# A change to a kernel

A Trainium2 kernel in Tile for eight cores. Each change is traced through the code before it is run; then its result is given, and at the end why.

## The inputs

From the reference program:

~~~python
kernel_name = 'mk_audio_tower_d1_tok_audfeat512_r4_a30714'
~~~

The reference program's inputs, by name, type and shape, before any split over the cores:

~~~text
x: bfloat16 [64, 375, 128]
L0_tok_W: bfloat16 [128, 2048]
L0_tok_b: bfloat16 [128]
L0_attn_w_qkv: bfloat16 [128, 384]
L0_attn_w_out: bfloat16 [128, 128]
L0_attn_b_out: bfloat16 [128]
L0_ffn_w1: bfloat16 [64, 128, 256]
L0_ffn_b1: bfloat16 [64, 256]
L0_ffn_w2: bfloat16 [64, 256, 128]
L0_ffn_b2: bfloat16 [64, 128]
L0_ffn_router_w: bfloat16 [128, 64]
L0_ffn_router_b: bfloat16 [64]
~~~

## The kernel

This version passes the check below.

~~~python
import numpy as np
import ml_dtypes
from concourse import mybir
BF = mybir.dt.bfloat16
F32 = mybir.dt.float32
AF = mybir.ActivationFunctionType
OP = mybir.AluOpType
AX = mybir.AxisListType
NP = 4
NT = 46
TOK = 368
E = 64
H = 256
D = 128
def input_shard_spec():
    return {"x": (("core_a", "core_b", "hbm"), None, None)}
def _consts():
    bf = ml_dtypes.bfloat16
    ident = np.eye(128, dtype=np.float32)
    kmask = np.zeros((128, 8, NT), np.float32)
    for h in range(8):
        kmask[16 * h:16 * h + 16, h, :] = 0.25
    vmask = np.zeros((128, 34), np.float32)
    vmask[0:46, 0:16] = 1.0
    vmask[46:92, 16:32] = 1.0
    vmask[0:46, 32] = 1.0
    vmask[46:92, 33] = 1.0
    sel = np.eye(128, dtype=np.float32)
    sel[127, :] = -1.0
    sel[:, 127] = 0.0
    allc = np.concatenate([ident, sel, kmask.reshape(128, -1), vmask], axis=1)
    return allc.astype(bf)
def kernel(tc, ins, outs):
    nc = tc.nc
    x, out = ins["x"], outs[0]
    ctab = nc.inline_tensor(_consts(), name="ctab")
    NC_ = 256 + 8 * NT + 34
    NEV = 16
    ET = mybir.EngineType
    GT = 184
    CE = 16
    dcomb = [nc.dram_tensor(f"dcomb{g}", [E, GT], BF) for g in range(2)]
    with tc.sbuf_pool(name="big", bufs=1) as big, tc.sbuf_pool(name="wk", bufs=2) as wk, \
            tc.manual_schedule(engines={ET.PE, ET.Activation, ET.DVE, ET.Pool}):
        cst = big.tile([128, NC_], BF, name="cst")
        ident = cst[:, 0:128]
        sel = cst[:, 128:256]
        kmask = cst[:, 256:256 + 8 * NT]
        vmask = cst[:, 256 + 8 * NT:NC_]
        X = big.tile([96, NP, 8, 128], BF, name="X")
        xT = [big.tile([128, 1032], BF, name=f"xT{j}") for j in range(NP)]
        xTv = [t[:, 0:1024].rearrange("d (r s m) -> d r s m", r=8, s=2) for t in xT]
        xf = x[:, :, :].flatten().rearrange("(r d) -> r d", d=128)
        Wsb = big.tile([128, 2048], BF, name="Wsb")
        wqkv = big.tile([128, 384], BF, name="wqkv")
        wout = big.tile([128, 128], BF, name="wout")
        brow = big.tile([1, 2, 128], BF, name="brow")
        rw = big.tile([128, E], BF, name="rw")
        rbrow = big.tile([1, E], BF, name="rbrow")
        rlast = big.tile([1, E], BF, name="rlast")
        b2sb = big.tile([E, D], BF, name="b2sb")
        w1 = big.tile([128, E, H], BF, name="w1")
        w2 = big.tile([128, E, 2, D], BF, name="w2")
        w1d, w2d, b1d = ins["L0_ffn_w1"], ins["L0_ffn_w2"], ins["L0_ffn_b1"]
        def xrows(b, n):
            return xf[375 * b:375 * b + n, :].rearrange("(m r) d -> m (r d)", r=8)
        def load_x1(s, j):
            nc.sync.dma_start(out=X[48 * s:48 * s + 48, j].rearrange("m r d -> m (r d)"), in_=xrows(2 * j + s, 384))
        wz = big.tile([128, 512], BF, name="wz")
        nc.vector.memset(wz[:], 0.0)
        nc.vector.memset(X[64:96, 3, :, :], 0.0)
        nc.scalar.dma_start(out=cst[:, 0:128], in_=ctab[:, 0:128])
        nc.scalar.dma_start(out=Wsb[:, 0:1024], in_=ins["L0_tok_W"][:, 0:1024])
        nc.scalar.dma_start(out=Wsb[:, 1024:2048], in_=ins["L0_tok_W"][:, 1024:2048])
        nc.scalar.dma_start(out=cst[:, 128:NC_], in_=ctab[:, 128:NC_])
        for j in range(3):
            load_x1(0, j)
            load_x1(1, j)
        load_x1(0, 3)
        nc.sync.dma_start(out=X[48:80, 3].rearrange("m r d -> m (r d)"), in_=xrows(7, 256))
        nc.sync.dma_start(out=X[80:94, 3].rearrange("m r d -> m (r d)"),
                          in_=xf[2625 + 256:2625 + 368, :].rearrange("(m r) d -> m (r d)", r=8))
        nc.sync.dma_start(out=X[94:95, 3, 0:7].rearrange("m r d -> m (r d)"),
                          in_=xf[2625 + 368:3000, :].rearrange("(m r) d -> m (r d)", r=7))
        nc.gpsimd.dma_start(out=brow[:, 0], in_=ins["L0_tok_b"][:].unsqueeze(0))
        nc.gpsimd.dma_start(out=brow[:, 1], in_=ins["L0_attn_b_out"][:].unsqueeze(0))
        nc.gpsimd.dma_start(out=rlast[:], in_=ins["L0_ffn_router_w"][127:128, :])
        nc.gpsimd.dma_start(out=rbrow[:], in_=ins["L0_ffn_router_b"][:].unsqueeze(0))
        nc.gpsimd.dma_start(out=wqkv[:], in_=ins["L0_attn_w_qkv"][:, :])
        nc.gpsimd.dma_start(out=rw[:], in_=ins["L0_ffn_router_w"][:, :])
        nc.gpsimd.dma_start(out=wout[:], in_=ins["L0_attn_w_out"][:, :])
        nc.gpsimd.dma_start(out=b2sb[:], in_=ins["L0_ffn_b2"][:, :])
        nc.sync.dma_start(out=w1[127:128, :, :], in_=b1d[:, :].unsqueeze(0))
        lbs = {}
        NS = 5
        def load_w1r(k, eng):
            sl = slice(8 * k, 8 * k + 8)
            eng.dma_start(out=w1[0:112, sl], in_=w1d[sl, 0:112, :].rearrange("e d h -> d e h"))
            eng.dma_start(out=w1[112:127, sl], in_=w1d[sl, 112:127, :].rearrange("e d h -> d e h"))
        def load_lb(k, eng):
            sl = slice(8 * k, 8 * k + 8)
            lb = wk.tile([128, 8, H], BF, name="lb", bufs=4)
            lbs[k] = lb
            if 8 * k < NEV:
                eng.dma_start(out=lb[:], in_=w1d[sl].rearrange("e d h -> d e h"))
            else:
                eng.dma_start(out=lb[:], in_=w1d[sl, 127:128, :].rearrange("e d h -> d e h").to_broadcast([128, 8, H]))
        def load_w1(k, eng):
            if 8 * k >= NEV:
                load_w1r(k, eng)
            load_lb(k, eng)
        def load_w2(k, eng):
            sl = slice(8 * k, 8 * k + 8)
            eng.dma_start(out=w2[:, sl], in_=w2d[sl].rearrange("e (p c) d -> p e c d", c=2))
        for k in range(NS):
            load_w1(k, nc.sync)
            if k == 2:
                for q in range(3):
                    load_w2(q, nc.sync)
            elif k > 2:
                load_w2(k, nc.sync)
        load_w1r(5, nc.sync)
        nc.scalar.preload_act_table_set("natural_log_exp_and_others")
        ones = big.tile([1, 128], BF, name="ones")
        nc.vector.memset(ones[:], 1.0)
        x2 = [big.tile([128, 2, 128], BF, name=f"x2_{g}") for g in range(2)]
        eps = big.tile([128, 1], F32, name="eps")
        nc.vector.memset(eps[:], 1e-5)
        mhalf = big.tile([128, 2], F32, name="mhalf")
        nc.vector.memset(mhalf[:], -0.5)
        for j in range(NP):
            nc.vector.memset(xT[j][:, 0:1024].rearrange("d (a m) -> d a m", m=64)[:, :, 48:64], 0.0)
            nc.vector.memset(xT[j][:, 1024:1032], 0.0)
        for g in range(2):
            nc.vector.memset(x2[g][:, :, 127:128], 1.0)
        Vbd = [big.tile([92, 2, 2, 4, 34], BF, name=f"Vbd{g}") for g in range(2)]
        rwp = big.tile([128, E], BF, name="rwp")
        x2T = [big.tile([128, 2, 2, NT], BF, name=f"x2T{g}") for g in range(2)]
        hb = [big.tile([128, 2, 128], BF, name=f"hb{g}") for g in range(2)]
        WT = big.tile([128, 16, 128], BF, name="WT")
        combT = [big.tile([E, 2, 2 * NT], BF, name=f"combT{g}") for g in range(2)]
        ysb = [big.tile([128, GT], BF, name=f"ysb{g}") for g in range(2)]
        osb = [big.tile([92, 2 * D], BF, name=f"osb{g}") for g in range(2)]
        every = [big.tile([92, 8, 2 * D], BF, name=f"every{g}") for g in range(2)]
        nsub = [NEV // 4]
        nev = [0]
        def w1_sub(n=1):
            for _ in range(n):
                i = nsub[0]
                if i >= 16:
                    return
                sl = slice(4 * i, 4 * i + 4)
                nc.gpsimd.tensor_tensor(w1[0:127, sl], w1[0:127, sl], lbs[i // 2][0:127, 4 * (i % 2):4 * (i % 2) + 4],
                                        op=OP.subtract)
                nsub[0] += 1
        with tc.psum_pool(name="ph", bufs=1) as ph:
            hpt = [ph.tile([128, 512], F32, name=f"hps{g}") for g in range(2)]
            hps = [hpt[j // 2][:, 128 * (j % 2):128 * (j % 2) + 128] for j in range(NP)]
            y = hpt[0][:].rearrange("p (g t) -> p g t", g=2)[:, :, 0:GT]
            T = [dict(), dict()]
            wt = [None]
            def warm(n, w=128):
                for _ in range(n):
                    nc.tensor.matmul(wt[0][:, 0:w], wz[:, 0:128], wz[:, 0:w], start=True, stop=True,
                                     skip_group_check=True)
            pools = [None, None]
            def ptile(g, shape, dt=F32):
                return pools[g].tile(shape, dt, name="p", tag="p")
            def stats(g, nm):
                mv = wk.tile([128, 2, 2], F32, name=nm + "v", bufs=2)
                st = wk.tile([128, 2, 6], F32, name=nm + "s", bufs=2)
                for a in range(2):
                    nc.vector.bn_stats(st[:, a], hps[2 * g + a])
                for a in range(2):
                    nc.vector.bn_aggr(mv[:, a], st[:, a])
                T[g]["mv"] = mv
            def rstd(g, nm):
                r1 = wk.tile([128, 2], F32, name=nm + "m", bufs=2)
                nc.scalar.activation(r1[:], T[g]["mv"][:, :, 1], AF.Ln, bias=eps[:])
                r2 = wk.tile([128, 2], F32, name=nm + "e", bufs=2)
                nc.scalar.activation(r2[:], r1[:], AF.Exp, scale=-0.5)
                T[g]["rs"] = r2
            evq = []
            def EVm(n=1):
                for _ in range(n):
                    i = nev[0]
                    if 2 * i >= NEV:
                        return
                    pe = ptile(1, [128, 512])
                    nc.tensor.matmul(pe[:], sel, lbs[i // 4][:, 2 * (i % 4):2 * (i % 4) + 2].rearrange("p e h -> p (e h)"),
                                     start=True, stop=True)
                    evq.append((i, pe))
                    nev[0] += 1
            def EVa(n=1):
                for _ in range(n):
                    if evq:
                        i, pe = evq.pop(0)
                        nc.scalar.copy(w1[0:127, 2 * i:2 * i + 2].rearrange("p e h -> p (e h)"), pe[0:127, :])
            def EV(n=1):
                for _ in range(n):
                    EVm()
                    EVa()
            def rstd_pool(g, nm):
                r1 = wk.tile([128, 2], F32, name=nm + "m", bufs=2)
                nc.gpsimd.tensor_scalar(r1[:], T[g]["mv"][:, :, 1], 1e-5, None, op0=OP.add)
                r2 = wk.tile([128, 2], F32, name=nm + "e", bufs=2)
                nc.gpsimd.tensor_tensor(r2[:], r1[:], mhalf[:], op=OP.pow)
                T[g]["rs"] = r2
            def xpose_w(i):
                pt = ptile(0, [128, 4, 128], BF)
                Wv = Wsb[:].rearrange("e (d p) -> e p d", p=16)
                for q in range(4):
                    nc.tensor.transpose(pt[:, q], Wv[:, 4 * i + q, :], ident[:, :])
                if i % 2 == 1:
                    nc.scalar.copy(WT[:, 4 * i:4 * i + 4], pt[:])
                else:
                    nc.vector.tensor_copy(WT[:, 4 * i:4 * i + 4], pt[:])
            def s_x(j):
                g = j // 2
                pt = ptile(g, [128, 8, 96], BF)
                for r in range(8):
                    nc.tensor.transpose(pt[:, r], X[:, j, r, :], ident[0:96, 0:96])
                pv = pt[:].rearrange("d r (s m) -> d r s m", s=2)
                if j == 0:
                    nc.vector.tensor_copy(xTv[j][:, :, :, 0:48], pv)
                else:
                    nc.scalar.copy(xTv[j][:, :, :, 0:48], pv)
                nc.vector.memset(xTv[j][:, 7, :, 46:47], 0.0)
            def s_patch(j):
                if True:
                    nc.tensor.matmul(hps[j], ones[:], brow[:, 0], start=(j % 2 == 0), stop=False, skip_group_check=True)
                    for p in range(16):
                        o = 128 * (p % 8) + p // 8
                        nc.tensor.matmul(hps[j], xT[j][:, o:o + 128], WT[:, p], start=False, stop=(p == 15),
                                         skip_group_check=True)
            def s_ln1(g):
                stats(g, "a")
            def s_rs1(g):
                rstd(g, "a")
            def s_nb(g):
                nb = wk.tile([128, 1], F32, name="nb", bufs=4)
                nc.vector.scalar_tensor_tensor(nb[:], T[g]["mv"][:, 1, 0:1], -1.0, T[g]["rs"][:, 1:2], op0=OP.mult, op1=OP.mult)
                T[g]["nb"] = nb
            def norm(g, out0, out1, w):
                s_nb(g)
                nc.vector.tensor_scalar(out0, hps[2 * g][:, 0:w], T[g]["mv"][:, 0, 0:1], T[g]["rs"][:, 0:1],
                                        op0=OP.subtract, op1=OP.mult)
                nc.scalar.activation(out1, hps[2 * g + 1][:, 0:w], AF.Identity, scale=T[g]["rs"][:, 1:2], bias=T[g]["nb"][:])
            def s_st(g, a):
                if a == 0:
                    T[g]["mv"] = wk.tile([128, 2, 2], F32, name="av", bufs=2)
                    T[g]["st"] = wk.tile([128, 2, 6], F32, name="as", bufs=2)
                nc.vector.bn_stats(T[g]["st"][:, a], hps[2 * g + a])
            def s_ag(g):
                for a in range(2):
                    nc.vector.bn_aggr(T[g]["mv"][:, a], T[g]["st"][:, a])
            def s_hn(g):
                hn = wk.tile([128, 2, 128], BF, name="hn", bufs=2)
                norm(g, hn[:, 0], hn[:, 1], 128)
                T[g]["hn"] = hn
            def s_hnT(g):
                pt = ptile(g, [128, 2, 128], BF)
                for a in range(2):
                    nc.tensor.transpose(pt[:, a], T[g]["hn"][:, a], ident[:, :])
                hnT = wk.tile([128, 4, 64], BF, name="hnT", bufs=2)
                nc.scalar.copy(hnT[:].rearrange("p s n -> p (s n)"), pt[:].rearrange("p a n -> p (a n)"))
                T[g]["hnT"] = hnT
            def s_qk(g):
                hf = T[g]["hnT"][:].rearrange("p s n -> p (s n)")
                pq = ptile(g, [128, 2, 256])
                nc.tensor.matmul(pq[:, 1], wqkv[:, 128:256], hf, start=True, stop=True)
                nc.tensor.matmul(pq[:, 0], wqkv[:, 0:128], hf, start=True, stop=True)
                kT = wk.tile([128, 4, 64], BF, name="kT", bufs=2)
                nc.scalar.copy(kT[:].rearrange("p s n -> p (s n)"), pq[:, 1])
                qT = wk.tile([128, 4, 64], BF, name="qT", bufs=2)
                nc.scalar.copy(qT[:].rearrange("p s n -> p (s n)"), pq[:, 0])
                T[g].update(kT=kT, qT=qT)
            def s_hnd(g):
                hnd = wk.tile([128, 4, 2, NT], BF, name="hnd", bufs=2)
                nc.vector.tensor_copy(hnd[:], T[g]["hnT"][:, :, 0:NT].unsqueeze(2).to_broadcast([128, 4, 2, NT]))
                T[g]["hnd"] = hnd
            def s_kbd(g, a):
                if a == 0:
                    T[g]["Kbd"] = [None, None]
                Kbd = wk.tile([128, 2, 8, NT], BF, name="Kbd", bufs=4)
                nc.vector.tensor_tensor(
                    Kbd[:],
                    T[g]["kT"][:, 2 * a:2 * a + 2, 0:NT].unsqueeze(2).to_broadcast([128, 2, 8, NT]),
                    kmask.rearrange("p (h k) -> p h k", h=8).unsqueeze(1).to_broadcast([128, 2, 8, NT]), op=OP.mult)
                T[g]["Kbd"][a] = Kbd
            def s_S(g, a):
                ps = ptile(g, [128, 8, NT])
                for s in range(2):
                    nc.tensor.matmul(ps[64 * s:64 * s + 64].rearrange("p h k -> p (h k)"),
                                     T[g]["qT"][:, 2 * a + s], T[g]["Kbd"][a][:, s].rearrange("p h k -> p (h k)"),
                                     start=True, stop=True)
                T[g]["ps", a] = ps
            def s_mx(g, a):
                mx = wk.tile([128, 8], F32, name="mx", bufs=4)
                nc.vector.tensor_reduce(mx[:], T[g]["ps", a][:], op=OP.max, axis=AX.X)
                T[g]["mx", a] = mx
            def s_sub(g, a):
                sx = wk.tile([128, 8, NT], F32, name="sx", bufs=4)
                nc.vector.tensor_tensor(sx[:], T[g]["ps", a][:], T[g]["mx", a][:].unsqueeze(2).to_broadcast([128, 8, NT]),
                                        op=OP.subtract)
                T[g]["sx", a] = sx
            def s_V(g):
                pv = ptile(g, [92, 4, 128])
                for s in range(4):
                    nc.tensor.matmul(pv[:, s], T[g]["hnd"][:, s].rearrange("p a n -> p (a n)"), wqkv[:, 256:384],
                                     start=True, stop=True, skip_group_check=True)
                T[g]["pv"] = pv
            def s_Vm(g):
                pv = T[g]["pv"]
                nc.vector.tensor_tensor(
                    Vbd[g][:, :, :, :, 0:32].rearrange("p a s g c -> p (a s g) c"),
                    pv[:].rearrange("p s (g c) -> p (s g) c", c=32),
                    vmask[0:92, 0:32].unsqueeze(1).to_broadcast([92, 16, 32]), op=OP.mult)
            def s_exp(g, a):
                P = wk.tile([128, 8 * NT], BF, name="P", bufs=4)
                nc.scalar.activation(P[:], T[g]["sx", a][:].rearrange("p h k -> p (h k)"), AF.Exp)
                T[g]["P", a] = P
            def s_PT(g, a, eng):
                if a == 0:
                    T[g]["PT"] = wk.tile([92, 2, 4, 128], BF, name="PT", bufs=2)
                pp = ptile(g, [92, 4, 128], BF)
                for q in range(4):
                    nc.tensor.transpose(pp[:, q], T[g]["P", a][:, 92 * q:92 * q + 92], ident[:, :])
                if eng == "a":
                    nc.scalar.copy(T[g]["PT"][:, a], pp[:])
                else:
                    nc.vector.tensor_copy(T[g]["PT"][:, a], pp[:])
            def s_PV(g):
                po = ptile(g, [128, 2, 4, 34])
                for a in range(2):
                    for s in range(2):
                        for q in range(4):
                            nc.tensor.matmul(po[64 * s:64 * s + 64, a, q], T[g]["PT"][:, a, q, 64 * s:64 * s + 64],
                                             Vbd[g][:, a, s, q], start=True, stop=True, skip_group_check=True)
                ri = wk.tile([128, 8, 2], F32, name="ri", bufs=2)
                pog = po[:].rearrange("p a q c -> p (a q) c")
                nc.vector.reciprocal(ri[:], pog[:, :, 32:34])
                on = wk.tile([128, 2, 128], BF, name="on", bufs=2)
                nc.vector.tensor_tensor(
                    on[:].rearrange("p a (q b c) -> p (a q) b c", q=4, b=2),
                    pog[:, :, 0:32].rearrange("p g (b c) -> p g b c", b=2),
                    ri[:].unsqueeze(3).to_broadcast([128, 8, 2, 16]), op=OP.mult)
                T[g]["on"] = on
            def s_oT(g):
                pt = ptile(g, [128, 2, 128], BF)
                for a in range(2):
                    nc.tensor.transpose(pt[:, a], T[g]["on"][:, a], ident[:, :])
                oT = wk.tile([128, 2, 128], BF, name="oT", bufs=2)
                nc.scalar.copy(oT[:], pt[:])
                T[g]["oT"] = oT
            def s_bo(g):
                for a in range(2):
                    nc.tensor.matmul(hps[2 * g + a], ones[:], brow[:, 1], start=False, stop=False, skip_group_check=True)
            def s_out(g):
                for a in range(2):
                    nc.tensor.matmul(hps[2 * g + a], T[g]["oT"][:, a], wout[:], start=False, stop=True,
                                     skip_group_check=True)
            def s_ln2(g):
                stats(g, "b")
            def s_rs2(g):
                rstd(g, "b")
            def s_x2(g):
                norm(g, x2[g][:, 0, 0:127], x2[g][:, 1, 0:127], 127)
            def s_x2T(g):
                pt = ptile(g, [128, 2, 2, 64], BF)
                for a in range(2):
                    nc.tensor.transpose(pt[:, a].rearrange("p s n -> p (s n)"), x2[g][:, a], ident[:, :])
                nc.vector.tensor_copy(x2T[g][:], pt[:, :, :, 0:NT])
                nc.scalar.copy(hb[g][:], hpt[g][:, 0:256].rearrange("p (a d) -> p a d", a=2))
            def s_logit(g):
                pl = ptile(g, [92, 2, E])
                for a in range(2):
                    nc.tensor.matmul(pl[:, a], x2T[g][:, a].rearrange("p s n -> p (s n)"), rwp[:], start=True, stop=True,
                                     skip_group_check=True)
                nm = wk.tile([92, 2], F32, name="nm", bufs=2)
                nc.vector.tensor_reduce(nm[:], pl[:], op=OP.max, axis=AX.X, negate=True)
                nl = wk.tile([92, 2, E], F32, name="nl", bufs=2)
                nc.vector.tensor_scalar(nl[:], pl[:], -1.0, None, op0=OP.mult)
                T[g].update(nl=nl, pl=pl, nm=nm)
            def s_e1(g):
                e1 = wk.tile([92, 2, E], F32, name="e1", bufs=2)
                sm = wk.tile([92, 2], F32, name="sm", bufs=2)
                for a in range(2):
                    nc.scalar.activation(e1[:, a], T[g]["pl"][:, a], AF.Exp, bias=T[g]["nm"][:, a:a + 1],
                                         accum_out=sm[:, a:a + 1])
                T[g].update(e1=e1, sm=sm)
            def s_th1(g):
                nh = wk.tile([92, 2], F32, name="nh", bufs=1)
                nc.vector.tensor_scalar(nh[:], T[g]["nm"][:], 0.5, None, op0=OP.mult)
                th = wk.tile([92, 2, E], F32, name="th", bufs=2)
                for a in range(2):
                    nc.scalar.activation(th[:, a], T[g]["pl"][:, a], AF.Tanh, bias=nh[:, a:a + 1], scale=0.5)
                T[g]["th"] = th
            def s_th2(g, nm):
                th = T[g]["th"]
                nc.vector.tensor_scalar(th[:], th[:], -1.0, 1.0, op0=OP.mult, op1=OP.add)
                re = wk.tile([92, 2, E], F32, name="re", bufs=2)
                nc.vector.reciprocal(re[:], th[:])
                ex = wk.tile([92, 2, E], F32, name=nm, bufs=2)
                nc.vector.tensor_scalar(ex[:], re[:], 2.0, -1.0, op0=OP.mult, op1=OP.add)
                T[g][nm] = ex
            def s_th3(g):
                sm = wk.tile([92, 2], F32, name="sm", bufs=2)
                nc.vector.tensor_reduce(sm[:], T[g]["e1"][:], op=OP.add, axis=AX.X)
                r1 = wk.tile([92, 2], F32, name="r1", bufs=2)
                nc.vector.reciprocal(r1[:], sm[:])
                nc.vector.tensor_scalar(r1[:], r1[:], 0.5, None, op0=OP.mult)
                r2 = wk.tile([92, 2], F32, name="r2", bufs=2)
                nc.vector.tensor_scalar(r2[:], r1[:], -1.0, None, op0=OP.mult)
                th = wk.tile([92, 2, E], F32, name="th", bufs=2)
                for a in range(2):
                    nc.scalar.activation(th[:, a], T[g]["e1"][:, a], AF.Tanh, scale=r1[:, a:a + 1], bias=r2[:, a:a + 1])
                T[g]["th"] = th
            def s_top(g, rnd):
                nl = T[g]["nl"]
                m8 = wk.tile([92, 2, 8], F32, name="m8", bufs=4)
                for a in range(2):
                    nc.vector.max(m8[:, a], nl[:, a])
                if rnd == 2:
                    nc.vector.memset(m8[:, :, 6:8], 3.0e38)
                for a in range(2):
                    nc.vector.match_replace(nl[:, a], m8[:, a], nl[:, a], -3.0e38)
            def s_top0(g):
                s_top(g, 0)
            def s_r(g):
                r1 = wk.tile([92, 2], F32, name="r1", bufs=2)
                nc.vector.reciprocal(r1[:], T[g]["sm"][:])
                r2 = wk.tile([92, 2], F32, name="r2", bufs=2)
                nc.vector.tensor_scalar(r2[:], r1[:], -1.0, None, op0=OP.mult)
                T[g].update(r1=r1, r2=r2)
            def s_z(g):
                r1, r2 = T[g]["r1"], T[g]["r2"]
                z = wk.tile([92, 2, E], F32, name="z", bufs=2)
                for a in range(2):
                    nc.scalar.activation(z[:, a], T[g]["e1"][:, a], AF.Exp, scale=r1[:, a:a + 1], bias=r2[:, a:a + 1])
                T[g]["z"] = z
            def s_top1(g):
                s_top(g, 1)
            def s_top2(g):
                s_top(g, 2)
            def s_comb(g):
                cw = wk.tile([92, 2, E], F32, name="cw", bufs=2)
                cs = wk.tile([92, 2], F32, name="cs", bufs=2)
                for a in range(2):
                    nc.vector.scalar_tensor_tensor(cw[:, a], T[g]["nl"][:, a], -1.0e38, T[g]["z"][:, a], op0=OP.is_gt,
                                                   op1=OP.mult, accum_out=cs[:, a:a + 1])
                rc = wk.tile([92, 2], F32, name="rc", bufs=2)
                nc.vector.reciprocal(rc[:], cs[:])
                cmb = wk.tile([92, 2, E], BF, name="cmb", bufs=2)
                nc.vector.tensor_tensor(cmb[:], cw[:], rc[:].unsqueeze(2).to_broadcast([92, 2, E]), op=OP.mult)
                T[g]["cmb"] = cmb
            def s_combT(g):
                pc = ptile(1, [E, 2, 92], BF)
                for a in range(2):
                    nc.tensor.transpose(pc[:, a], T[g]["cmb"][:, a], ident[0:92, 0:92])
                nc.vector.tensor_copy(combT[g][:], pc[:])
                nc.sync.dma_start(out=dcomb[g][:, :], in_=combT[g][:].rearrange("e a t -> e (a t)"))
            cbs = {}
            def s_cb(g, lo, hi):
                cb = wk.tile([128, CE, GT], BF, name="cb", bufs=6)
                nc.sync.dma_start(out=cb[:, 0:hi - lo], in_=dcomb[g][lo:hi, :].unsqueeze(0).to_broadcast([128, hi - lo, GT]))
                for e in range(lo, hi):
                    cbs[(g, e)] = (cb, e - lo)
            def s_y0(g):
                yg = y[:, g]
                nc.tensor.matmul(yg, b2sb[:], combT[g][:].rearrange("e a t -> e (a t)"), start=(g == 0), stop=False,
                                 skip_group_check=True)
                iv = ident.rearrange("p (s n) -> p s n", s=2)[:, :, 0:NT]
                for a in range(2):
                    nc.tensor.matmul(y[:, g, 92 * a:92 * a + 92], hb[g][:, a], iv, start=False, stop=False,
                                     skip_group_check=True)
            stages = [s_patch, s_ln1, s_rs1, s_hn, s_hnT, s_qk, s_kbd, s_S, s_V, s_exp, s_PT, s_PV, s_oT, s_out,
                      s_ln2, s_rs2, s_x2, s_x2T, s_logit, s_top0, s_z, s_top1, s_top2, s_comb]
            with tc.psum_pool(name="pB", bufs=2) as pB:
                pools[1] = pB
                with tc.psum_pool(name="pA", bufs=3) as pA, tc.psum_pool(name="pW", bufs=1) as pW:
                    wt[0] = pW.tile([128, 512], F32, name="wt")
                    pools[0] = pA
                    warm(5, 512)
                    s_x(0)
                    warm(2, 512)
                    s_x(1)
                    warm(2, 512)
                    xpose_w(0)
                    xpose_w(1)
                    xpose_w(2)
                    xpose_w(3)
                    nc.vector.tensor_copy(
                        Vbd[0][:, :, :, :, 32:34].rearrange("p a s g c -> p (a s g) c"),
                        vmask[0:92, 32:34].unsqueeze(1).to_broadcast([92, 16, 2]))
                    nc.vector.tensor_copy(
                        Vbd[1][:, :, :, :, 32:34].rearrange("p a s g c -> p (a s g) c"),
                        vmask[0:92, 32:34].unsqueeze(1).to_broadcast([92, 16, 2]))
                    pr = ptile(0, [128, E])
                    nc.tensor.matmul(pr[:], ones[:], rlast[:], start=True, stop=True)
                    nc.vector.tensor_tensor(rwp[:], rw[:], pr[:], op=OP.subtract)
                    nc.gpsimd.dma_start(out=rwp[127:128, :], in_=rbrow[:])
                    s_x(2)
                    s_x(3)
                    for j in range(NP):
                        s_patch(j)
                    s_ln1(0)
                    s_rs1(0)
                    s_hn(0)
                    s_st(1, 0)
                    s_hnT(0)
                    EVm(2)
                    s_st(1, 1)
                    s_ag(1)
                    s_hnd(0)
                    s_qk(0)
                    s_rs1(1)
                    s_kbd(0, 0)
                    s_kbd(0, 1)
                    warm(3)
                    s_S(0, 0)
                    s_S(0, 1)
                    s_hn(1)
                    EVa(2)
                    s_mx(0, 0)
                    s_V(0)
                    s_hnT(1)
                    s_sub(0, 0)
                    s_mx(0, 1)
                    s_exp(0, 0)
                    s_bo(0)
                    s_qk(1)
                    s_sub(0, 1)
                    s_Vm(0)
                    s_PT(0, 0, "v")
                    s_exp(0, 1)
                    s_PT(0, 1, "v")
                    EV(1)
                    w1_sub(4)
                    s_hnd(1)
                    s_kbd(1, 0)
                    s_PV(0)
                    EV(1)
                    s_kbd(1, 1)
                    s_S(1, 0)
                    s_oT(0)
                    s_mx(1, 0)
                    s_out(0)
                    s_bo(1)
                    EV(1)
                    s_ln2(0)
                    s_rs2(0)
                    s_sub(1, 0)
                    s_S(1, 1)
                    EV(1)
                    s_x2(0)
                    s_mx(1, 1)
                    s_x2T(0)
                    s_exp(1, 0)
                    s_sub(1, 1)
                    s_logit(0)
                    EVm(1)
                    s_e1(0)
                    s_exp(1, 1)
                    s_r(0)
                    s_top0(0)
                    EVa(1)
                    s_z(0)
                    s_top1(0)
                    s_top2(0)
                    s_comb(0)
                    EV(1)
                    w1_sub(2)
                with tc.psum_pool(name="pf", bufs=2) as pf:
                    Bst = [lambda: (s_V(1), s_Vm(1)), lambda: s_PT(1, 0, "a"), lambda: s_PT(1, 1, "v"), lambda: s_PV(1), lambda: s_oT(1),
                           lambda: s_out(1), lambda: (s_ln2(1), rstd_pool(1, "b")), lambda: s_x2(1), lambda: s_x2T(1),
                           lambda: s_logit(1), lambda: (s_th1(1), s_top0(1)), lambda: s_th2(1, "e1"), lambda: s_th3(1),
                           lambda: s_top1(1), lambda: s_th2(1, "z"), lambda: s_top2(1), lambda: s_comb(1), lambda: s_combT(1)]
                    items = [(g, i) for g in range(2) for i in range(E // 2)]
                    NI = len(items)
                    NPE = 4
                    G = {}
                    G2 = {}
                    CP = {}
                    mp = [0]
                    qp = [0]
                    def mult(n):
                        g, i = items[n]
                        if n < NPE:
                            cbe = CP.pop(n)[:]
                        else:
                            cb, o = cbs[(g, 2 * i)]
                            cbe = cb[:, o:o + 2].rearrange("p e t -> p (e t)")
                        g2 = wk.tile([128, 2, 2 * GT], BF, name="g2", bufs=4)
                        nc.vector.tensor_tensor(g2[:], G.pop(n)[:], cbe.unsqueeze(1).to_broadcast([128, 2, 2 * GT]), op=OP.mult)
                        G2[n] = g2
                    def cpm(n):
                        g, i = items[n]
                        cp = ptile(1, [128, 2 * GT])
                        for q in range(2):
                            nc.tensor.matmul(cp[:, GT * q:GT * q + GT], ident[0:E, 2 * i + q:2 * i + q + 1].to_broadcast([E, 128]),
                                             combT[g][:].rearrange("e a t -> e (a t)"), start=True, stop=True,
                                             skip_group_check=True)
                        CP[n] = cp
                    def mm1(n):
                        g, i = items[n]
                        hh = pf.tile([128, 2, 512], F32, name="hh")
                        for q in range(2):
                            for c in range(2):
                                nc.tensor.matmul(hh[:, c, GT * q:GT * q + GT],
                                                 w1[:, 2 * i + q, :].rearrange("d (p c) -> d c p", c=2)[:, c],
                                                 x2T[g][:].rearrange("p a s n -> p (a s n)"), start=True, stop=True,
                                                 skip_group_check=True)
                        gt = wk.tile([128, 2, 2 * GT], BF, name="g", bufs=6)
                        nc.scalar.activation(gt[:], hh[:, :, 0:2 * GT], AF.Gelu)
                        G[n] = gt
                    def mm2(n):
                        g, i = items[n]
                        g2 = G2.pop(n)
                        if i == 0:
                            s_y0(g)
                        for q in range(2):
                            for c in range(2):
                                nc.tensor.matmul(y[:, g], w2[:, 2 * i + q, c], g2[:, c, GT * q:GT * q + GT], start=False,
                                                 stop=(i == E // 2 - 1 and q == 1 and c == 1), skip_group_check=True)
                    def fin1(g):
                        nc.scalar.copy(ysb[g][:], y[:, g])
                    def fin2(g):
                        po = ptile(1, [92, 2, D], BF)
                        for k in range(2):
                            nc.tensor.transpose(po[:, k], ysb[g][:].rearrange("d (i k) -> d k i", k=2)[:, k], ident[:, :])
                        nc.vector.tensor_copy(osb[g][:], po[:].rearrange("p k d -> p (k d)"))
                    def lag(n):
                        return 2
                    for n in range(NI + 8):
                        if n >= 2 and n % 4 != 3 and Bst:
                            Bst.pop(0)()
                        if n < NI:
                            mm1(n)
                        L = lag(n)
                        while mp[0] <= min(n - L, NI - 1):
                            m = mp[0]
                            if m < NPE:
                                cpm(m)
                            mult(m)
                            mp[0] += 1
                        while qp[0] <= min(n - L - 1, NI - 1):
                            mm2(qp[0])
                            if qp[0] == 31:
                                fin1(0)
                            if qp[0] == 33:
                                fin2(0)
                            qp[0] += 1
                        if n == 1:
                            s_combT(0)
                            load_lb(5, nc.sync)
                            s_cb(0, 2 * NPE, 16)
                            s_cb(0, 16, 32)
                            load_w2(5, nc.sync)
                            s_cb(0, 32, 48)
                            load_w1(6, nc.sync)
                            s_cb(0, 48, 56)
                            load_w1(7, nc.sync)
                            load_w2(6, nc.sync)
                            s_cb(0, 56, 64)
                            load_w2(7, nc.sync)
                            w1_sub(2)
                        elif 12 < n < 30 and n % 2 == 0:
                            w1_sub(1)
                        if n > 1 and not Bst and (1, 0) not in cbs:
                            for k in range(4):
                                s_cb(1, CE * k, CE * k + CE)
                        if mp[0] == NI and qp[0] == NI:
                            break
                    fin1(1)
                    fin2(1)
        ov = out[:, :, :].flatten().rearrange("(r g i f) -> g i r f", r=8, g=2, f=2 * D) if len(out.shape) == 3 else \
            out[:, :].flatten().rearrange("(r g i f) -> g i r f", r=8, g=2, f=2 * D)
        with tc.collective(replica_groups=[list(range(8))], shared_outs=[every[0][:], every[1][:]], sems=2) as cc:
            for g in range(2):
                sem = cc.sems[g]
                inc = cc.remote_dma_broadcast_einops(every[g][:], osb[g][:], remote_sem=sem, repeat="R p f -> S p R f")
                cc.wait_inc(sem, inc, acquire=[every[g][:]])
        for g in range(2):
            nc.sync.dma_start(out=ov[g], in_=every[g][:])
~~~

## The check

Each version is built for the chip and then run in the instruction-level simulator with its race detector on. The run must end, and the outputs must be finite and agree with the reference within bounds. A version can fail by a data race, a semaphore race, a deadlock, NaN or inf, wrong values, a read of memory that it has not written, or a refusal by the build. The simulator fills memory that was never written with NaN and refuses most reads of bytes that still belong to an earlier tile. Tile gives a tile its slot at its first write; tiles of one tag take their slots in the order in which the code first writes them, while other ready work may be reordered; a deadlock over slots is found when the kernel is built.

## Change 1, to the kernel above

~~~diff
--- before.py
+++ after.py
@@ -25,17 +25,14 @@
     vmask[46:92, 16:32] = 1.0
     vmask[0:46, 32] = 1.0
     vmask[46:92, 33] = 1.0
-    sel = np.eye(128, dtype=np.float32)
-    sel[127, :] = -1.0
-    sel[:, 127] = 0.0
-    allc = np.concatenate([ident, sel, kmask.reshape(128, -1), vmask], axis=1)
+    allc = np.concatenate([ident, kmask.reshape(128, -1), vmask], axis=1)
     return allc.astype(bf)
 def kernel(tc, ins, outs):
     nc = tc.nc
     x, out = ins["x"], outs[0]
     ctab = nc.inline_tensor(_consts(), name="ctab")
-    NC_ = 256 + 8 * NT + 34
-    NEV = 16
+    NC_ = 128 + 8 * NT + 34
+    NPB = 4
     ET = mybir.EngineType
     GT = 184
     CE = 16
@@ -44,9 +41,8 @@
             tc.manual_schedule(engines={ET.PE, ET.Activation, ET.DVE, ET.Pool}):
         cst = big.tile([128, NC_], BF, name="cst")
         ident = cst[:, 0:128]
-        sel = cst[:, 128:256]
-        kmask = cst[:, 256:256 + 8 * NT]
-        vmask = cst[:, 256 + 8 * NT:NC_]
+        kmask = cst[:, 128:128 + 8 * NT]
+        vmask = cst[:, 128 + 8 * NT:NC_]
         X = big.tile([96, NP, 8, 128], BF, name="X")
         xT = [big.tile([128, 1032], BF, name=f"xT{j}") for j in range(NP)]
         xTv = [t[:, 0:1024].rearrange("d (r s m) -> d r s m", r=8, s=2) for t in xT]
@@ -90,6 +86,11 @@
         nc.gpsimd.dma_start(out=rw[:], in_=ins["L0_ffn_router_w"][:, :])
         nc.gpsimd.dma_start(out=wout[:], in_=ins["L0_attn_w_out"][:, :])
         nc.gpsimd.dma_start(out=b2sb[:], in_=ins["L0_ffn_b2"][:, :])
+        lrow = []
+        for k in range(NPB):
+            lr = wk.tile([1, 8, H], BF, name="lr", tag="cb", bufs=6)
+            nc.scalar.dma_start(out=lr[:], in_=ins["L0_ffn_w1"][8 * k:8 * k + 8, 127:128, :].rearrange("e d h -> d e h"))
+            lrow.append(lr)
         nc.sync.dma_start(out=w1[127:128, :, :], in_=b1d[:, :].unsqueeze(0))
         lbs = {}
         NS = 5
@@ -98,27 +99,18 @@
             eng.dma_start(out=w1[0:112, sl], in_=w1d[sl, 0:112, :].rearrange("e d h -> d e h"))
             eng.dma_start(out=w1[112:127, sl], in_=w1d[sl, 112:127, :].rearrange("e d h -> d e h"))
         def load_lb(k, eng):
-            sl = slice(8 * k, 8 * k + 8)
-            lb = wk.tile([128, 8, H], BF, name="lb", bufs=4)
-            lbs[k] = lb
-            if 8 * k < NEV:
-                eng.dma_start(out=lb[:], in_=w1d[sl].rearrange("e d h -> d e h"))
-            else:
-                eng.dma_start(out=lb[:], in_=w1d[sl, 127:128, :].rearrange("e d h -> d e h").to_broadcast([128, 8, H]))
+            lbs[k] = wk.tile([128, 8, H], BF, name="lb", bufs=4)
+            eng.dma_start(out=lbs[k][:], in_=w1d[8 * k:8 * k + 8, 127:128, :].rearrange("e d h -> d e h").to_broadcast([128, 8, H]))
         def load_w1(k, eng):
-            if 8 * k >= NEV:
-                load_w1r(k, eng)
-            load_lb(k, eng)
+            load_w1r(k, eng)
+            if k >= NPB:
+                load_lb(k, eng)
         def load_w2(k, eng):
             sl = slice(8 * k, 8 * k + 8)
             eng.dma_start(out=w2[:, sl], in_=w2d[sl].rearrange("e (p c) d -> p e c d", c=2))
         for k in range(NS):
             load_w1(k, nc.sync)
-            if k == 2:
-                for q in range(3):
-                    load_w2(q, nc.sync)
-            elif k > 2:
-                load_w2(k, nc.sync)
+            load_w2(k, nc.sync)
         load_w1r(5, nc.sync)
         nc.scalar.preload_act_table_set("natural_log_exp_and_others")
         ones = big.tile([1, 128], BF, name="ones")
@@ -142,16 +134,16 @@
         ysb = [big.tile([128, GT], BF, name=f"ysb{g}") for g in range(2)]
         osb = [big.tile([92, 2 * D], BF, name=f"osb{g}") for g in range(2)]
         every = [big.tile([92, 8, 2 * D], BF, name=f"every{g}") for g in range(2)]
-        nsub = [NEV // 4]
-        nev = [0]
+        nsub = [0]
         def w1_sub(n=1):
             for _ in range(n):
                 i = nsub[0]
                 if i >= 16:
                     return
                 sl = slice(4 * i, 4 * i + 4)
-                nc.gpsimd.tensor_tensor(w1[0:127, sl], w1[0:127, sl], lbs[i // 2][0:127, 4 * (i % 2):4 * (i % 2) + 4],
-                                        op=OP.subtract)
+                eng = nc.vector if i >= 14 else nc.gpsimd
+                eng.tensor_tensor(w1[0:127, sl], w1[0:127, sl], lbs[i // 2][0:127, 4 * (i % 2):4 * (i % 2) + 4],
+                                  op=OP.subtract)
                 nsub[0] += 1
         with tc.psum_pool(name="ph", bufs=1) as ph:
             hpt = [ph.tile([128, 512], F32, name=f"hps{g}") for g in range(2)]
@@ -180,26 +172,6 @@
                 r2 = wk.tile([128, 2], F32, name=nm + "e", bufs=2)
                 nc.scalar.activation(r2[:], r1[:], AF.Exp, scale=-0.5)
                 T[g]["rs"] = r2
-            evq = []
-            def EVm(n=1):
-                for _ in range(n):
-                    i = nev[0]
-                    if 2 * i >= NEV:
-                        return
-                    pe = ptile(1, [128, 512])
-                    nc.tensor.matmul(pe[:], sel, lbs[i // 4][:, 2 * (i % 4):2 * (i % 4) + 2].rearrange("p e h -> p (e h)"),
-                                     start=True, stop=True)
-                    evq.append((i, pe))
-                    nev[0] += 1
-            def EVa(n=1):
-                for _ in range(n):
-                    if evq:
-                        i, pe = evq.pop(0)
-                        nc.scalar.copy(w1[0:127, 2 * i:2 * i + 2].rearrange("p e h -> p (e h)"), pe[0:127, :])
-            def EV(n=1):
-                for _ in range(n):
-                    EVm()
-                    EVa()
             def rstd_pool(g, nm):
                 r1 = wk.tile([128, 2], F32, name=nm + "m", bufs=2)
                 nc.gpsimd.tensor_scalar(r1[:], T[g]["mv"][:, :, 1], 1e-5, None, op0=OP.add)
@@ -462,7 +434,7 @@
                 nc.sync.dma_start(out=dcomb[g][:, :], in_=combT[g][:].rearrange("e a t -> e (a t)"))
             cbs = {}
             def s_cb(g, lo, hi):
-                cb = wk.tile([128, CE, GT], BF, name="cb", bufs=6)
+                cb = wk.tile([128, CE, GT], BF, name="cb", tag="cb", bufs=6)
                 nc.sync.dma_start(out=cb[:, 0:hi - lo], in_=dcomb[g][lo:hi, :].unsqueeze(0).to_broadcast([128, hi - lo, GT]))
                 for e in range(lo, hi):
                     cbs[(g, e)] = (cb, e - lo)
@@ -502,6 +474,11 @@
                     nc.gpsimd.dma_start(out=rwp[127:128, :], in_=rbrow[:])
                     s_x(2)
                     s_x(3)
+                    for k in range(NPB):
+                        lbs[k] = wk.tile([128, 8, H], BF, name="lb", bufs=4)
+                        nc.gpsimd.partition_broadcast(lbs[k][:].rearrange("p e h -> p (e h)"),
+                                                      lrow[k][:].rearrange("p e h -> p (e h)"))
+                    w1_sub(9)
                     for j in range(NP):
                         s_patch(j)
                     s_ln1(0)
@@ -509,19 +486,18 @@
                     s_hn(0)
                     s_st(1, 0)
                     s_hnT(0)
-                    EVm(2)
+                    warm(6)
                     s_st(1, 1)
                     s_ag(1)
                     s_hnd(0)
                     s_qk(0)
+                    warm(10)
                     s_rs1(1)
                     s_kbd(0, 0)
                     s_kbd(0, 1)
-                    warm(3)
                     s_S(0, 0)
                     s_S(0, 1)
                     s_hn(1)
-                    EVa(2)
                     s_mx(0, 0)
                     s_V(0)
                     s_hnT(1)
@@ -530,47 +506,46 @@
                     s_exp(0, 0)
                     s_bo(0)
                     s_qk(1)
+                    warm(6)
                     s_sub(0, 1)
                     s_Vm(0)
                     s_PT(0, 0, "v")
+                    warm(6)
                     s_exp(0, 1)
                     s_PT(0, 1, "v")
-                    EV(1)
-                    w1_sub(4)
+                    warm(6)
                     s_hnd(1)
                     s_kbd(1, 0)
                     s_PV(0)
-                    EV(1)
+                    warm(4)
                     s_kbd(1, 1)
                     s_S(1, 0)
                     s_oT(0)
+                    warm(5)
                     s_mx(1, 0)
                     s_out(0)
                     s_bo(1)
-                    EV(1)
                     s_ln2(0)
                     s_rs2(0)
                     s_sub(1, 0)
                     s_S(1, 1)
-                    EV(1)
+                    warm(16)
                     s_x2(0)
                     s_mx(1, 1)
                     s_x2T(0)
+                    warm(4)
                     s_exp(1, 0)
                     s_sub(1, 1)
                     s_logit(0)
-                    EVm(1)
+                    warm(5)
                     s_e1(0)
                     s_exp(1, 1)
                     s_r(0)
                     s_top0(0)
-                    EVa(1)
                     s_z(0)
                     s_top1(0)
                     s_top2(0)
                     s_comb(0)
-                    EV(1)
-                    w1_sub(2)
                 with tc.psum_pool(name="pf", bufs=2) as pf:
                     Bst = [lambda: (s_V(1), s_Vm(1)), lambda: s_PT(1, 0, "a"), lambda: s_PT(1, 1, "v"), lambda: s_PV(1), lambda: s_oT(1),
                            lambda: s_out(1), lambda: (s_ln2(1), rstd_pool(1, "b")), lambda: s_x2(1), lambda: s_x2T(1),
~~~

### Trace

1. The hunks in the diff's order.
 - `_consts`: `sel` is dropped, so the table is ident, kmask, vmask. `NC_` becomes 128+368+34 = 530, and `NEV` gives way to `NPB = 4`.
 - `cst` views: kmask moves to columns 128:496 and vmask to 496:530.
 - New `lrow`: four tiles [1, 8, 256] BF, tag "cb", bufs 6, loaded on the scalar queue.
 - `load_lb`, `load_w1`, load loop: `load_w1r` runs for every k. `load_lb` runs only for k >= 4. `load_w2(k)` runs in each trip.
 - `w1_sub`: it starts at 0, and i >= 14 goes to `nc.vector`.
 - `EVm`, `EVa`, `EV` and their calls are gone, with `warm` calls in their place.
 - `s_cb`: explicit tag "cb", same bufs.
 - After `s_x(3)`: four new `lb` tiles, `partition_broadcast` on Pool, then `w1_sub(9)`.
 - The later `w1_sub(4)` and `w1_sub(2)` in the first part are removed.

2. Constants. Does any reader still expect the old columns? `ctab` is 128+368+34 = 530 wide, and the two loads `cst[:, 0:128]` and `cst[:, 128:NC_]` cover all 530 columns. `vmask` has 34 columns at 496:530, so `vmask[0:92, 32:34]` is inside. The only reader of `sel` was `EVm`, which is deleted. No stale name remains.

3. `lrow`. Source `ins["L0_ffn_w1"][8*k:8*k+8, 127:128, :]` rearranged "e d h -> d e h" is [1, 8, 256], matching `lr`. It is 4096 bytes per partition, against 16*184*2 = 5888 for `cb`, so the shared slot keeps its size. The "cb" order is lr0..lr3, then five `s_cb(0, ...)` tiles, then four `s_cb(1, ...)` tiles. With 6 slots, the third `s_cb(0, ...)` tile is the first to need an `lr` slot back, and the `lr` tiles have one reader each, the broadcast. For the `lr` slots this tag asks only that the broadcasts run.

4. `w1` rows. Who now writes w1[0:127] for experts 0 to 15? Formerly `EVa` wrote them. Now `load_w1(k)` calls `load_w1r` for k = 0..4, `load_w1r(5, ...)` follows, and `load_w1(6)` and `load_w1(7)` come at n == 1. Rows 0:112 and 112:127 together with the `b1d` row 127 make 128. All 64 experts are loaded.

5. Count of `w1_sub`. Nine at the start (i = 0..8), two at n == 1 (i = 9, 10), then n = 14, 16, ..., 28, which is 8 calls and more than the five left. i = 9 reads lbs[4], and i = 10 reads lbs[5], whose `load_lb(5, nc.sync)` stands above it in the n == 1 block. i = 14, 15 read lbs[7] on the vector engine. Both inputs start at partition 0, so the Trainium skill's vector page on SBUF inputs that start in different quadrants raises nothing. Every index has a writer in the code.

6. The `lb` slots: is the order of first writes still one that four buffers can serve? Every `lb` tile comes from `wk.tile([128, 8, H], BF, name="lb", bufs=4)`, one tag with four slots. In the load loop:
 - k = 0: `if k >= NPB` is false, so there is no `lb`.
 - k = 1, 2, 3: the same.
 - k = 4: `load_lb(4, nc.sync)` creates lbs[4] and issues its DMA, the first write.
 After that, `load_w1r(5, ...)` makes no `lb`. So the first tile written in this tag is lbs[4], not lbs[0].

7. Next come the broadcasts: `for k in range(NPB): lbs[k] = wk.tile(...)` with `nc.gpsimd.partition_broadcast(lbs[k]...)`. The first writes in code order are lbs[4] by DMA, lbs[0], lbs[1], lbs[2], lbs[3]. Slots: lbs[4] takes slot 0, lbs[0] slot 1, lbs[1] slot 2, lbs[2] slot 3. lbs[3] is the fifth tile and needs one of the four to be released.

8. Who can release one before the broadcast of lbs[3]? The only readers of `lbs` are now the `w1_sub` instructions, since `EVm` was removed.
 - lbs[0] is last read by i = 1, lbs[1] by i = 3 and lbs[2] by i = 5. All are on `nc.gpsimd` and come from `w1_sub(9)`, which stands after the whole broadcast loop.
 - lbs[4] is last read by i = 9, at n == 1, later still.
 None of the four has a last reader ahead of the fourth broadcast.

9. Could the subtractions be moved ahead of that broadcast? The block is opened with `tc.manual_schedule(engines={ET.PE, ET.Activation, ET.DVE, ET.Pool})`, and both the broadcasts and i = 0..8 are Pool instructions, so Pool keeps its written order. The broadcast of lbs[3] waits for a release. Every release waits for a Pool subtraction, and that subtraction stands behind the waiting broadcast. The cycle is closed.

10. Could lbs[4] get its slot later, after lbs[0..3]? SP is not in the manual set, so its other work may move. But tiles of one tag are first written in the order in which the code writes them, and the lbs[4] DMA is written in the load loop, far above the broadcasts. It depends only on an input, so nothing holds it back. Were it to come last, lbs[0..3] would fill the four slots, i = 1 would free one and i = 8 could follow. The stated order excludes that.

11. How did the old order avoid this? There the sync loop wrote lbs[0], [1], [2], [3], then [4]. lbs[0] and lbs[1] were read by PE matmuls in `EVm`, lbs[2] and lbs[3] by Pool subtractions, and none of these readers was blocked behind lbs[4]'s DMA. The change moved the first four writes below the fifth and onto the engine that also holds the readers.

12. Remaining places. The `warm` calls all lie inside the `pW` block, write only `wt` from the zeroed `wz`, and stay on PE. The broadcast's operands are in SBUF, [1, 2048] to [128, 2048], so the Trainium skill's bar on GpSimd touching PSUM is not met. Its further operand rules are not in the printed lines. `cst` shrinks by 256 bytes and no tag grows, so space does not tighten.

13. Weighing. The slot cycle on `lb` (five tiles, four slots, all releases on Pool behind the fifth write) holds on every schedule the rules allow, and it is found when the kernel is built, before any value is computed. No competing fault turned up. The forecast is a deadlock over slots at build. The doubt left is whether lbs[4] might take its slot after the broadcasts.

Verdict before the run: it deadlocks (chance of passing: 10 in 100).

### Result

The version deadlocked.

~~~text
concourse.bass_interp.DeadlockException: Deadlock detected!
Tile lb_310 (needed by I-311, InstPartitionBroadcast from kernel.py::479) is waiting for a slot of tag 'lb' (without tag= or offset=, a tile's tag is its name) of pool 'wk' (bufs=4); all of that tag's slots are held by lb_166, lb_304, lb_306, lb_308.
If the tiles on a line above must be live at the same time, raise bufs= for their tag or give some of them another tag.
Core 0, ins I-312, InstTensorTensor from kernel.py::145 deadlocked waiting for instruction I-311, InstPartitionBroadcast from kernel.py::479 to start in instruction I-312
Core 0, ins I-313, InstTensorTensor from kernel.py::145 deadlocked waiting for instruction I-312, InstTensorTensor from kernel.py::145 to start in instruction I-313
Core 0, ins I-314, InstTensorTensor from kernel.py::145 deadlocked waiting for instruction I-313, InstTensorTensor from kernel.py::145 to start in instruction I-314
Core 0, ins I-318, InstTensorTensor from kernel.py::145 deadlocked waiting for instruction I-311, InstPartitionBroadcast from kernel.py::479 to complete in instruction I-318
Core 0, ins I-319, InstTensorTensor from kernels/tile_own_c2dd20
~~~

## Trying a fix

Steps 7 to 9 found this. Slot holders are lb_166 (`lbs[4]`) and lb_304, lb_306, lb_308 (`lbs[0]` to `lbs[2]`); lb_310 is `lbs[3]`. I-311 is its broadcast, ahead of I-312 (i = 0). The repair writes `lbs[4]` after the eight subtractions that free the slots.

~~~diff
--- before.py
+++ after.py
@@ -104,5 +104,5 @@
         def load_w1(k, eng):
             load_w1r(k, eng)
-            if k >= NPB:
+            if k > NPB:
                 load_lb(k, eng)
         def load_w2(k, eng):
@@ -479,5 +479,7 @@
                         nc.gpsimd.partition_broadcast(lbs[k][:].rearrange("p e h -> p (e h)"),
                                                       lrow[k][:].rearrange("p e h -> p (e h)"))
-                    w1_sub(9)
+                    w1_sub(8)
+                    load_lb(4, nc.sync)
+                    w1_sub(1)
                     for j in range(NP):
                         s_patch(j)
~~~

The four broadcasts now fill the four slots, and i = 0 to 7 free them all. `lbs[4]` then takes the slot of `lbs[0]` and is filled before i = 8; `lbs[5]` to `lbs[7]` need slots that i = 3, 5 and 7 free. The count stays four, so space is unchanged. Pool's ninth subtraction waits for an SP load, whose slot is freed by earlier Pool work. What the deadlock may still hide is a fault in the broadcasts themselves, which keeps some doubt. Chance of passing: 85 in 100.

The patched version passed the check.

The pass confirms the slot diagnosis and shows that no further fault fails the check; the patched version was not run on a chip. It cures the fault: `lbs[4]` is the fifth first write, and its slot is freed by Pool work that stands ahead of its reader. It gives up the early DMA of `lbs[4]`. Raising `bufs` to 5 is not open here: it takes 4096 more bytes per partition, and `big` and `wk` leave only about 1,000 of the about 208 KiB; no run tested that.

## Why change 1 failed

The deciding rule comes from the check's text: Tile gives a tile its slot at its first write, and tiles of one tag are first written in the order of the code. Before the change the DMAs wrote `lbs[0]` to `lbs[4]` in index order, and the readers of `lbs[0]` to `lbs[3]`, PE matmuls and Pool subtractions, did not queue behind the write that waited for a slot.

On a chip. The build stops while the instructions are being ordered, so no program exists and nothing reaches a chip.

The trace in hindsight. Steps 6 to 9 decided it and hold, and the message confirms the holders that step 7 listed and the Pool order of step 9.

The result settles the doubt that step 10 raised and step 13 kept: the early DMA of `lbs[4]` does hold a slot while the fourth broadcast waits. The patched version writes the order that step 10 imagined, with `lbs[4]` last. Step 12 left the broadcast's further operand rules open as unprinted; the patched version keeps the same broadcast and passes the check.

To carry over. When a change moves first writes or last readers of a tag's tiles, relist the tag's first writes in code order and count them against `bufs`. For each one over the count, check that some held slot can be released without waiting for that write: its readers must neither stand behind the write on an in-order engine nor wait for it through other work.
